# A change to a kernel

A Trainium2 kernel in raw Bass. Each change is traced through the code before it is run; then its result is given, and at the end why.

## The inputs

The reference program's inputs, by name, type and shape:

~~~text
x: float32 [32, 64, 512]
ctx_4096: float32 [32, 64, 512]
mask_1x1xSxS2_ff0: float32 [1, 1, 64, 64]
g_xattn: float32 [1]
g_ffn: float32 [1]
L0_xattn_Wq: float32 [4096, 512]
L0_xattn_Wk: float32 [1024, 512]
L0_xattn_Wv: float32 [1024, 512]
L0_xattn_Wo: float32 [512, 4096]
L0_xattn_q_norm_w: float32 [128]
L0_xattn_k_norm_w: float32 [128]
L0_ffn_gate_w: float32 [16, 512]
L0_ffn_w_gate_up: float32 [16, 256, 512]
L0_ffn_w_down: float32 [16, 512, 128]
L0_ffn_shared_w_gate_up: float32 [1024, 512]
L0_ffn_shared_w_down: float32 [512, 512]
~~~

## The kernel

This version passes the check below. Parts that the changes do not touch are left out, as marked.

~~~python
from contextlib import ExitStack
import numpy as np
import concourse.bass as bass
from concourse import mybir
F32 = mybir.dt.float32
F32R = mybir.dt.float32r
BF16 = mybir.dt.bfloat16
I32 = mybir.dt.int32
U32 = mybir.dt.uint32
ALU = mybir.AluOpType
ACT = mybir.ActivationFunctionType
AX = mybir.AxisListType.X
P = 128
B, S, D = 32, 64, 512
T = B * S
KD = D // P
H, KVH, HD = 32, 8, 128
HG = H // KVH
NT = T // P
CT = 2 * P
NC = T // CT
CB = CT // S
STEPS = KVH * NC
E, EI = 16, 128
SI = 512
NB = (2 * T + E * (P - 1)) // P
# ... lines 27 to 34 left out
def build(nc, x, ctxT, wk, wv, w_att, w_shd, mask, g_x, g_f, q_w, k_w, gate, w_gu, w_dn, out):
    kbuf = nc.dram_tensor("kbuf", [STEPS, P, CT], F32, kind="Internal").ap()
    vbuf = nc.dram_tensor("vbuf", [STEPS, P, CT], F32, kind="Internal").ap()
# ... lines 38 to 41 left out
    v_st = vbuf.rearrange("(g c) p (b t) -> c b p g t", g=KVH, b=2)
    h2_t = h2buf.rearrange("(n p) d -> n p d", p=P)
    y_t = ybuf[0:2 * T].rearrange("(s n p) d -> n p s d", s=2, p=P)
    with ExitStack() as ctx:
        def sb(name, shape, dt=F32, stack=ctx):
            return stack.enter_context(nc.sbuf_tensor(name, shape, dt))
        def sem(name):
            return ctx.enter_context(nc.semaphore(name))
        ident = sb("ident", [P, P])
        mhalf = sb("mhalf", [P, 16])
        maskb = sb("maskb", [P, S])
# ... lines 53 to 76 left out
        with ExitStack() as a:
            W = [[sb(f"w{p}{'hl'[q]}", [P, 4096], F32R, a) for q in range(2)] for p in range(2)]
# ... lines 79 to 96 left out
        with ExitStack() as a:
# ... lines 98 to 100 left out
            vo = sb("vo", [P, KVH * HD], F32, a)
            kn = sb("kn", [P, KVH, HD], F32, a)
            ko = sb("ko", [P, KVH, P], F32, a)
            ksq = sb("ksq", [P, 2, 4, HD], F32, a)
# ... lines 105 to 111 left out
            ve1 = sb("ve1", [P, 1], F32, a)
            rs1 = sb("rs1", [P, 1], F32, a)
        with ExitStack() as a:
            qs = sb("qs", [P, 2, 2 * CB, S], F32, a)
# ... lines 116 to 126 stand in the diff
            ones32 = sb("ones32", [P, 32], F32, a)
            qv = sb("qv", [P, 8], F32, a)
            qr = sb("qr", [P, 8], F32, a)
            mx = sb("mx", [P, 8], F32, a)
# ... lines 131 to 179 left out
        PS = [ctx.enter_context(nc.psum_tensor(f"ps{q}", [P, 512], F32)) for q in range(8)]
        setup_in, ident_ok, pool_const, const_act, const_dve = (
            sem("setup_in"), sem("ident_ok"), sem("pool_const"), sem("const_act"), sem("const_dve"))
        ctx_in, x_in, k_stored, v_stored = sem("ctx_in"), sem("x_in"), sem("k_stored"), sem("v_stored")
        kvw_in = [sem(f"kvw_in{q}") for q in range(len(KV_PIECES))]
        kvw_hi, kvw_lo, ctx_hi, ctx_lo = sem("kvw_hi"), sem("kvw_lo"), sem("ctx_hi"), sem("ctx_lo")
        k_done, k_sq, k_ss, k_var, k_rt, kn_done = (
            sem("k_done"), sem("k_sq"), sem("k_ss"), sem("k_var"), sem("k_rt"), sem("kn_done"))
        v_done, v_evac, kT_done, kT_evac = sem("v_done"), sem("v_evac"), sem("kT_done"), sem("kT_evac")
        ln_st, ln_mv, ln_var, ln_rt, h_done, hT_done, hT_hi, hT_lo = (
# ... lines 190 to 202 stand in the diff
        x3_in, x1_done, st_done, mv_done, var3, rt3, nb_ok, h2_done, h2_act, h2_stored, h2T_done, h2T_hi, h2T_lo = (
            [sem("x3_in0"), sem("x3_in1")], sem("x1_done"), sem("st_done"), sem("mv_done"), sem("var3"), sem("rt3"),
            sem("nb_ok"), sem("h2_done"), sem("h2_act"), [sem(f"h2_stored{q}") for q in range(4)], sem("h2T_done"), sem("h2T_hi"), sem("h2T_lo"))
        shd_in, shd_hi, shd_lo = sem("shd_in"), sem("shd_hi"), sem("shd_lo")
        g_in, g_hi_ok, g_lo_ok, lg_done, lg_evac, lgt_done = (
            sem("g_in"), sem("g_hi_ok"), sem("g_lo_ok"), sem("lg_done"), sem("lg_evac"), sem("lgt_done"))
        tri_ok, rank_out = sem("tri_ok"), sem("rank_out")
        rt_sub, rt_exp, rt_dve, rank_in, rank_done, slot_ok = (
            sem("rt_sub"), sem("rt_exp"), sem("rt_dve"), sem("rank_in"), sem("rank_done"), sem("slot_ok"))
        iota_ok, ohb_ok, ohr_ok, sidx_done, sidx_ok, didx_ok = (
            sem("iota_ok"), sem("ohb_ok"), sem("ohr_ok"), sem("sidx_done"), sem("sidx_ok"), sem("didx_ok"))
        gu_done, sil, act_f, act_hi, act_lo, dn_done, sh_done = (
            sem("gu_done"), sem("sil"), sem("act_f"), sem("act_hi"), sem("act_lo"), sem("dn_done"),
            sem("sh_done"))
        wgu_in, wgu_last, wdn_in = sem("wgu_in"), sem("wgu_last"), sem("wdn_in")
        xg_in, xgT_done, xgT_evac, eg_done, e_sil, e_act, eT_done, eT_evac, ed_done, ye_ok, y_st = (
            [sem(f"xg_in{q}") for q in range(3)], sem("xgT_done"), sem("xgT_evac"), sem("eg_done"),
            sem("e_sil"), sem("e_act"), sem("eT_done"), sem("eT_evac"), sem("ed_done"), sem("ye_ok"),
            [sem("y_st0"), sem("y_st1")])
        y_in, add1, add2, out_st = (
            [sem(f"y_in{q}") for q in range(YT)], sem("add1"), sem("add2"), sem("out_st"))
        y_scaled = sem("y_scaled")
        dve_mark, pool_mark, ones_ok = sem("dve_mark"), sem("pool_mark"), sem("ones_ok")
        ctx_first = [sem("ctx_first0"), sem("ctx_first1")]
# ... lines 227 to 236 left out
        def _(sp):
            for s in (v_stored, k_stored, *h2_stored, wgu_last):
                sp.sem_inc(s, 16)
            def first_context(tt):
                ts = slice(tt * P, (tt + 1) * P)
                sp.dma_start(craw[:, :, ts], ctxT[0][:, :, ts]).then_inc(ctx_first[tt], 16)
            first_context(0)
            for z, (c0, c1) in enumerate(KV_PIECES):
# ... lines 245 to 252 left out
            for j, g in enumerate((g_x, g_f)):
                sp.dma_start(gcol[:, j:j + 1], g.to_broadcast([P, 1])).then_inc(setup_in, 16)
            for j in range(2):
                sp.dma_start(maskb[j * S:(j + 1) * S, :], mask).then_inc(setup_in, 16)
# ... lines 257 to 262 stand in the diff
                        sp.wait_ge(h_done, n)
                    sp.wait_ge(x_in, 16 * (n + 1))
                    sp.dma_start(xt[(n + 1) % 2][:], x[n + 1]).then_inc(x_in, 16)
                if n % 2 == 0 and n + 2 < NT:
                    c = n // 2 + 1
                    sp.wait_ge(ctx_hi, c + 1)
                    sp.wait_ge(ctx_lo, c + 1)
                    sp.dma_start(craw[:], ctxT[c]).then_inc(ctx_in, 16)
                if n == NT - 1:
                    sp.wait_ge(v_done, 2 * (NT - 2))
# ... lines 273 to 279 stand in the diff
                                 w_att[0:NC].rearrange("s p n -> p s n")).then_inc(w0_in, 16)
                sp.wait_ge(v_evac, 2 * n + 4)
                sp.dma_start(v_st[n // 2, n % 2], vo[:].rearrange("p (g t) -> p g t", g=KVH)).then_inc(v_stored, 16)
                sp.wait_ge(kT_evac, 2 * n + 4)
# ... lines 284 to 288 left out
            def next_loads(d, odd, x_tiles=()):
                i = 2 * d + odd
                if odd:
                    sp.wait_ge(s_done, i + 1)
                    load_k(d + 1)
                sp.wait_ge(w_hi, i + 8)
                sp.wait_ge(w_lo, i + 8)
                sp.dma_start(wraw[:], w_att[i + NC]).then_inc(wr_in, 16)
                for n in x_tiles:
# ... lines 298 to 305 stand in the diff
            for t in range(NC - 1):
                next_loads((STEPS - NC) // 2 + t // 2, t % 2, {0: (), 1: (0, 1), 2: ()}.get(t, (2 * t - 4, 2 * t - 3)))
            def store_h2(n):
                sp.wait_ge(*h2_ready(n))
# ... lines 310 to 317 left out
            sp.dma_start(wraw[:], w_att[STEPS - 1 + NC]).then_inc(wr_in, 16)
# ... lines 319 to 372 left out
        def _(pool):
# ... lines 374 to 394 left out
            pool.wait_ge(kvw_lo, len(KV_PIECES))
            pool.memset(accf[:, 4096:8192], 0.0).then_inc(acc_zero, 1)
            pool.wait_ge(hT_lo, NT)
            pool.memset(ones32[:], 1.0).then_inc(acc_zero, 1)
# ... lines 399 to 413 stand in the diff
            def root_of_variance(z):
                n0, n1 = LN2_GROUPS[z]
                pool.wait_ge(var3, z + 1)
# ... lines 417 to 431 stand in the diff
            pool.iota(tokp[:], pattern=[[0, 1]], base=1, channel_multiplier=1,
                      allow_small_or_imprecise_dtypes=True).then_inc(iota_ok, 1)
            pool.iota(iota_r[:], pattern=[[1, P]], base=0, channel_multiplier=0,
                      allow_small_or_imprecise_dtypes=True).then_inc(iota_ok, 1)
# ... lines 436 to 451 left out
            def split_down(z):
                cs = slice(256 * z, 256 * z + 256)
                pool.wait_ge(shd_in, 16)
                pool.sem_inc(pool_mark, 1)
                pool.tensor_copy(dn_hi[:, cs], dn_raw[:, cs]).then_inc(shd_hi, 1)
                pool.wait_ge(shd_hi, z + 1)
                pool.tensor_tensor(dn_lo[:, cs], dn_raw[:, cs], dn_hi[:, cs], ALU.subtract).then_inc(shd_lo, 1)
# ... lines 459 to 468 left out
            for n in range(NT):
                pool.wait_ge(y_scaled, n + 1)
                pool.tensor_tensor(acc[:, n, :], y[n % YT][:, 0, :], acc[:, n, :], ALU.add).then_inc(add1, 1)
        def pv_view(bp, b2):
# ... lines 473 to 484 stand in the diff
            pe.matmul(dst, l_hi, r_lo, start=first, stop=False)
            pe.matmul(dst, l_lo, r_hi, start=False, stop=False)
            return pe.matmul(dst, l_hi, r_hi, start=False, stop=last)
        @block.tensor
        def _(pe):
# ... lines 490 to 493 left out
            pe.sem_inc(ss_done, 1)
            pe.sem_inc(o_done, 1)
            pe.sem_inc(pv_done, 2)
            def kv_half(j, cp, tt, bank=None, first=False):
                for k in range(KD):
                    if j == 0 and bank is not None:
                        pe.wait_ge(kvw_lo, k + 1)
                    if j == 1 and bank is not None and k % 2 == 0:
# ... lines 502 to 504 left out
                    w = slice((j % 2) * 2048 + k * 512, (j % 2) * 2048 + (k + 1) * 512)
                    ts = slice(tt * P, (tt + 1) * P)
                    mm = split_product(pe, PS[j if bank is None else bank][:], c_hi[cp][:, k, ts], c_lo[cp][:, k, ts],
                                       W[j // 2][0][:, w], W[j // 2][1][:, w], k == 0, k == KD - 1)
                return mm
# ... lines 510 to 513 left out
            def values_and_turns(n, cp, tt, bank=4):
                for j in range(2):
                    if j == 1 and isinstance(n, int) and n < 2:
                        pe.wait_ge(kvw_lo, len(KV_PIECES))
                    pe.wait_ge(v_evac, 2 * n + 1 + j)
                    kv_half(2 + j, cp, tt, first=isinstance(n, int) and n == 0).then_inc(v_done, 1)
                pe.wait_ge(h_done, n + 1)
                for k in range(KD):
                    mm = pe.transpose(PS[6][:, k * P:(k + 1) * P], h1[:, k * P:(k + 1) * P], ident[:])
                mm.then_inc(hT_done, 1)
                for j in range(2):
                    pe.wait_ge(kn_done, 2 * n + 3 + j)
                    pe.wait_ge(kT_evac, 2 * n + 1 + j)
                    for q in range(4):
                        mm = pe.transpose(PS[bank + j][:, q * P:(q + 1) * P], kn[:, 4 * j + q, :], ident[:])
                    mm.then_inc(kT_done, 1)
# ... lines 530 to 535 left out
            for j in range(2):
                for tt in range(2):
                    pe.wait_ge(ctx_hi, tt + 1)
                    pe.wait_ge(ctx_lo, tt + 1)
                    kv_half(j, 0, tt, bank=4 * tt + j).then_inc(k_done, 1)
            values_and_turns(0, 0, 0, bank=0)
# ... lines 542 to 546 left out
            def q_head(h, hp, pair, w, ks=range(KD)):
                for k in ks:
                    c0 = k * 512 + (2 * hp + h) * P
                    hc = [hT[:, bass.ds(2 * pair, 2), x_, k, :] for x_ in range(2)]
                    mm = split_product(pe, PS[h][:], w[0][:, c0:c0 + P], w[1][:, c0:c0 + P], hc[0], hc[1],
                                       k == 0, k == KD - 1)
                return mm
            def scores(d, hp):
                j = 2 * d + hp
                pe.wait_ge(q_copy, 2 * j + 2)
                pe.wait_ge(kt_in, 16 * d + 16)
                for b in range(2 * CB):
                    for h in range(2):
                        mm = pe.matmul(PS[3][h * S:(h + 1) * S, b * S:(b + 1) * S], qs[:, h, b], kt[:, b, :],
                                       start=True, stop=True)
                mm.then_inc(s_done, 1)
            def q_sums(j):
                pe.wait_ge(q_sq, 2 * j + 2)
                for r in range(4):
                    s0 = 32 * (r % 2)
                    mm = pe.matmul(PS[2][32 * r:32 * r + 32, 0:256], ones32[:], sq[:, r // 2, :, s0:s0 + 32],
                                   start=True, stop=True)
                mm.then_inc(ss_done, 1)
            def project_out(bp, w_o, heads):
                for h in heads:
                    c0 = 2048 + h * 512
                    lh, ll = (t[:, bp, h].rearrange("p b s -> p (b s)") for t in (ah, al))
                    mm = split_product(pe, PS[6 + bp][:], lh, ll, w_o[0][:, c0:c0 + 512],
                                       w_o[1][:, c0:c0 + 512], h == 0, h == HG - 1)
                if heads[-1] == HG - 1:
                    mm.then_inc(o_done, 1)
            def transpose_probs(i, odd, bank=2):
                for m in range(4):
                    if m % 2 == 0:
                        pe.wait_ge(p_ready, 2 * i + 1 + m // 2)
                    src = pb[:, 2 * m:2 * m + 2, :]
                    dst = PS[bank + m % 2][:, m // 2 * P:(m // 2 + 1) * P] if odd else PS[6][:, m * P:(m + 1) * P]
# ... lines 584 to 603 stand in the diff
                    mm = pe.transpose(PS[bank][:, k * P:(k + 1) * P], h2_tile(n)[:, k * P:(k + 1) * P], ident[:])
                mm.then_inc(h2T_done, 1)
            def gate_up_half(c, it, u, ks=range(KD)):
                for k in ks:
                    c0 = k * 2 * SI + u * SI + it * P
                    mm = split_product(pe, PS[2 * (it % 2) + u][:], W[0][0][:, c0:c0 + P],
                                       W[0][1][:, c0:c0 + P], hT[:, bass.ds(2 * c, 2), 0, k, :],
                                       hT[:, bass.ds(2 * c, 2), 1, k, :], k == 0, k == KD - 1)
                if ks[-1] == KD - 1:
                    mm.then_inc(gu_done, 1)
            def outputs(r, w_before, w_o, o_ready=None):
# ... lines 615 to 618 left out
                pe.wait_ge(pT_evac, 2 * r + 4)
# ... lines 620 to 623 left out
            def step(d, odd, pair_q, w_q, w_before, w_o, q_ready=None, o_ready=None, last=False):
                i = 2 * d + odd
# ... lines 626 to 628 left out
                q_head(0, 1 - odd, pair_q, w_q).then_inc(q_done, 1)
                pe.wait_ge(q_sq, 2 * i + 2)
                q_head(1, 1 - odd, pair_q, w_q, (0, 1))
                if last:
                    pe.wait_ge(ss_turned, i + 1)
# ... lines 634 to 636 left out
                if odd:
                    transpose_probs(i, odd)
                q_head(1, 1 - odd, pair_q, w_q, (2, 3)).then_inc(q_done, 1)
                probs_v(i - 1, 1 - odd)
                if last:
                    pe.wait_ge(h2T_lo, 2)
                scores(d + odd, 1 - odd)
# ... lines 644 to 647 left out
                if not odd:
                    pe.wait_ge(acc_done, 2 * i)
                    transpose_probs(i, odd)
                outputs(i - 1, w_before, w_o, o_ready)
            for k in range(KD):
                pe.wait_ge(w_lo, k + 1)
                mm = q_head(0, 0, 0, W[0], (k,))
            mm.then_inc(q_done, 1)
# ... lines 656 to 659 left out
            def opening():
                for i in range(2):
# ... lines 662 to 665 left out
                    pe.wait_ge(ss_turned, i + 1)
# ... lines 667 to 670 left out
                    else:
                        pe.wait_ge(pT_evac, 2)
# ... lines 673 to 679 left out
                pe.wait_ge(pT_evac, 4)
# ... lines 681 to 686 left out
                pe.wait_ge(ss_turned, 3)
# ... lines 688 to 746 left out
            def logits(c):
# ... lines 748 to 750 left out
                for k in range(KD):
                    for x_ in (1, 0):
                        mm = pe.matmul(PS[7][:], g_hl[:, k, :], hT[:, 2 * c:2 * c + 2, x_, k, :],
                                       start=(k == 0 and x_ == 1), stop=(k == KD - 1 and x_ == 0))
                mm.then_inc(lg_done, 1)
# ... lines 756 to 759 left out
            def down(c, it, tl):
                c0, ts = it * 512, slice(tl * P, (tl + 1) * P)
                parts = [act_part(c, it, x_)[:, ts] for x_ in range(2)]
                return split_product(pe, PS[4 * (c % 2) + tl][:], parts[0], parts[1],
                                     dn_hi[:, c0:c0 + 512], dn_lo[:, c0:c0 + 512], it == 0, it == 3)
            def down_by_slice(c):
                for it in range(1 if c == 0 else 0, 4):
                    pe.wait_ge(act_lo, 4 * c + it + 1)
                    for tl in range(4):
                        if it == 0 and c >= 2:
                            pe.wait_ge(sh_done, 4 * (c - 2) + tl + 1)
                        mm = down(c, it, tl)
                        if it == 3:
                            mm.then_inc(dn_done, 1)
            def down_by_tile(c):
                pe.wait_ge(act_lo, 4 * c + 4)
                for tl in range(4):
                    pe.wait_ge(sh_done, 4 * (c - 2) + tl + 1)
                    for it in range(4):
                        mm = down(c, it, tl)
                    mm.then_inc(dn_done, 1)
# ... lines 781 to 794 left out
            for n in range(NT):
                mm = pe.transpose(PS[4 + n // 8][:, n % 8 * 3 * E:(n % 8 + 1) * 3 * E], lgT[:, n * P:(n + 1) * P],
                                  ident[0:3 * E, 0:3 * E])
            mm.then_inc(lgt_done, 1)
# ... lines 799 to 806 left out
            for n in range(NT):
                mm = pe.matmul(PS[7][:, 0:E], onesb[:], rab[:, n, :], start=(n == 0), stop=(n == NT - 1))
            mm.then_inc(rank_done, 1)
# ... lines 810 to 813 left out
            for s in range(2):
                pe.wait_ge(ohr_ok, s + 1)
                for n in range(NT):
                    mm = pe.matmul(PS[7][:, 0:2 * NB], ohr[:, s, n, :], ohb[:, s, n].rearrange("p v b -> p (v b)"),
                                   start=(s == 0 and n == 0), stop=(s == 1 and n == NT - 1))
            mm.then_inc(sidx_done, 1)
            for it in range(3):
                gate_up(3, it)
            def expert_T(b, rounds, j):
                pe.wait_ge(xg_in[j % 3], 16 * rounds + 16 * (j // 3) + 16)
                for k in range(KD):
                    mm = pe.transpose(PS[j % 2][:, k * P:(k + 1) * P], xg[j % 3][:, k * P:(k + 1) * P], ident[:])
                mm.then_inc(xgT_done, 1)
            def expert_gate_up(b, q, e, ks):
                for k in ks:
                    mm = pe.matmul(PS[2 + q][:, 0:2 * EI], xgT[q][:, k, :],
                                   wgu[:, bass.ds(e, 1), k * 2 * EI:(k + 1) * 2 * EI].rearrange("p a n -> p (a n)"),
                                   start=(k == 0), stop=(k == KD - 1))
                if ks[-1] == KD - 1:
                    mm.then_inc(eg_done, 1)
# ... lines 834 to 857 left out
            def expert_step(b, six, j, early=False):
                q = j % 2
                if not isinstance(b, int) or b + 2 < NB:
# ... lines 861 to 897 left out
        def _(act):
            act.sem_inc(v_evac, 2)
            act.sem_inc(kT_evac, 2)
            act.sem_inc(a_hi, 4)
            def first_context(tt):
                ts = slice(tt * P, (tt + 1) * P)
                act.wait_ge(ctx_first[tt], 16)
                act.copy(c_hi[0][:, :, ts], craw[:, :, ts]).then_inc(ctx_hi, 1)
            first_context(0)
            for z, (c0, c1) in enumerate(KV_PIECES):
# ... lines 908 to 910 left out
                act.copy(W[c0 // 4096][0][:, c0 % 4096:c0 % 4096 + c1 - c0], accf[:, c0:c1]).then_inc(kvw_hi, 1)
            def split_first(slices):
                for z in slices:
                    act.copy(W[0][0][:, z * 512:(z + 1) * 512], accf[:, z * 512:(z + 1) * 512]).then_inc(w_hi, 1)
            def key_squares(count, j, bank):
                act.wait_ge(k_done, count)
                act.activation(ksq[:, j].rearrange("p g d -> p (g d)"), PS[bank][:], ACT.Square).then_inc(k_sq, 1)
            def kv_tile(c, n, cp, tt, n_last=False, squares_first=False, bank=4):
                if tt == 1 and not n_last:
                    act.wait_ge(ctx_in, 16 * c + 16)
                    act.copy(c_hi[1 - cp][:], craw[:]).then_inc(ctx_hi, 1)
# ... lines 922 to 929 left out
                for j in range(2):
                    act.wait_ge(v_done, 2 * n + 1 + j)
                    act.copy(vo[:, j * 512:(j + 1) * 512], PS[2 + j][:]).then_inc(v_evac, 1)
                act.wait_ge(hT_done, n + 1)
                act.copy(hT[:, bass.ds(c, 1), 0, :, tt * P:(tt + 1) * P].rearrange("p a k t -> p (a k) t"),
                         PS[6][:].rearrange("p (k t) -> p k t", k=KD)).then_inc(hT_hi, 1)
                act.wait_ge(k_stored, 16 * n + 16)
                for j in range(2):
                    act.wait_ge(kT_done, 2 * n + 1 + j)
                    act.activation(ko[:, 4 * j:4 * j + 4, :].rearrange("p g t -> p (g t)"), PS[bank + j][:],
# ... lines 940 to 948 left out
            kv_tile(0, 0, 0, 0, squares_first=True, bank=0)
# ... lines 950 to 960 left out
            def q_out(h, j):
                act.wait_ge(q_done, 2 * j + 1 + h)
                act.copy(qs[:, h].rearrange("p b s -> p (b s)"), PS[h][:]).then_inc(q_copy, 1)
# ... lines 964 to 967 left out
                for hp in range(2):
                    act.wait_ge(s_sub, 2 * j + 1 + hp)
                    act.activation(pb[:, CB * hp:CB * hp + CB, :], pb[:, CB * hp:CB * hp + CB, :], ACT.Exp).then_inc(
                        s_exp, 1)
# ... lines 972 to 985 stand in the diff
                    act.wait_ge(a_lo, 4 * i + 6)
                for b2 in range(2):
                    act.wait_ge(pv_done, 2 * i + 3 + b2)
                    act.copy(ah[:, bp, :, b2, :], pv_view(bp, b2)).then_inc(a_hi, 1)
            def split_slice(i, w, sl):
                act.wait_ge(wr_in, 16 * i + 16)
                act.copy(w[0][:, bass.ds(sl * 512, 512)] if not isinstance(sl, int) else
                         w[0][:, sl * 512:(sl + 1) * 512], wraw[:]).then_inc(w_hi, 1)
            def act_step(d, odd, w, sl):
                i = 2 * d + odd
                act.wait_ge(s_done, i + 1)
# ... lines 997 to 1008 stand in the diff
            def act_group(d0, p, t0=0):
                with act.Fori(t0, NC // 2) as t:
                    for odd in range(2):
                        act_step(d0 + t, odd, W[1 - p], 2 * t + odd)
            act.wait_ge(s_done, 1)
            q_out(0, 1)
            squares(0, 1)
# ... lines 1016 to 1022 stand in the diff
            squares(0, 2)
# ... lines 1024 to 1030 stand in the diff
            squares(0, 3)
            a_hi_tile(0, 0)
            exps(2)
            a_hi_tile(0, 1)
# ... lines 1035 to 1041 stand in the diff
            act_step(1, 1, W[1], 3)
            act_group(0, 0, 2)
            with act.Fori(0, KVH // 2 - 1) as gg:
                for p in range(2):
                    act_group(NC // 2 + NC * gg + NC // 2 * p, 1 - p)
            act.wait_ge(g_in, 16)
            act.wait_ge(const_dve, 2)
            act.copy(g_hl[:, :, 0:E], graw[:].rearrange("p (k e) -> p k e", k=KD)).then_inc(g_hi_ok, 1)
# ... lines 1050 to 1056 left out
            def h2T_out(n, bank):
                act.wait_ge(h2T_done, n + 1)
                act.copy(hT[:, n // 2, 0, :, (n % 2) * P:(n % 2 + 1) * P],
                         PS[bank][:].rearrange("p (k t) -> p k t", k=KD)).then_inc(h2T_hi, 1)
# ... lines 1061 to 1065 left out
            def logits_out(c):
                act.wait_ge(lg_done, c + 1)
                act.copy(lgT[:, c * 512:(c + 1) * 512], PS[7][0:3 * E, :]).then_inc(lg_evac, 1)
            for t in range(NC - 3):
                act_step((STEPS - NC + t) // 2, t % 2, W[0], t)
            i = STEPS - 3
# ... lines 1072 to 1078 stand in the diff
            a_hi_tile(i - 1, 1)
            split_slice(i, W[0], NC - 3)
            exps(i + 1)
            for n in range(4):
# ... lines 1083 to 1088 left out
            h2T_out(1, 3)
            q_out(1, i + 1)
            squares(1, i + 1)
            a_hi_tile(i - 1, 0)
# ... lines 1093 to 1103 stand in the diff
            a_hi_tile(i + 1, 0)
            normalise(4)
            a_hi_tile(i + 1, 1)
            normalise(6)
# ... lines 1108 to 1125 left out
            def xT_out(b, q):
                act.wait_ge(xgT_done, b + 1)
                act.copy(xgT[q][:].rearrange("p k t -> p (k t)"), PS[q][:]).then_inc(xgT_evac, 1)
# ... lines 1129 to 1141 left out
            def act_block(b, q):
                if not isinstance(b, int) or b + 2 < NB:
# ... lines 1144 to 1150 left out
            def act_round(c, it):
                act.copy(act_part(c, it, 0), act_raw[:, PLACE[c], it * 512:(it + 1) * 512]).then_inc(act_hi, 1)
# ... lines 1153 to 1164 left out
        def _(dve):
            dve.sem_inc(kn_done, 2)
            dve.sem_inc(a_lo, 4)
            dve.sem_inc(acc_done, 3)
            dve.sem_inc(act_f, 2)
            dve.sem_inc(ye_ok, 2)
            def first_context(tt):
                ts = slice(tt * P, (tt + 1) * P)
                dve.wait_ge(ctx_hi, tt + 1)
                dve.tensor_tensor(c_lo[0][:, :, ts], craw[:, :, ts], c_hi[0][:, :, ts],
                                  ALU.subtract).then_inc(ctx_lo, 1)
            first_context(0)
            def row_statistics(n, tt):
# ... lines 1178 to 1180 left out
                dve.sem_inc(dve_mark, 1)
# ... lines 1182 to 1184 left out
            def normalise_rows(n, tt):
                dve.wait_ge(ln_rt, n + 1)
                dve.tensor_scalar(h1[:], xt[tt][:], mv1[:, 0:1], rs1[:, 0:1], ALU.subtract,
                                  ALU.mult).then_inc(h_done, 1)
            for z, (c0, c1) in enumerate(KV_PIECES):
# ... lines 1190 to 1192 left out
                cs = slice(c0 % 4096, c0 % 4096 + c1 - c0)
                dve.tensor_tensor(W[c0 // 4096][1][:, cs], accf[:, c0:c1], W[c0 // 4096][0][:, cs],
                                  ALU.subtract).then_inc(kvw_lo, 1)
# ... lines 1196 to 1198 left out
            def rest_first(slices):
                for z in slices:
                    dve.wait_ge(w_hi, z + 1)
                    cs = slice(z * 512, (z + 1) * 512)
                    dve.tensor_tensor(W[0][1][:, cs], accf[:, cs], W[0][0][:, cs], ALU.subtract).then_inc(w_lo, 1)
            def key_variances(n):
# ... lines 1205 to 1208 left out
                dve.tensor_scalar(kv_[:], kss[:], 1.0 / HD, EPS, ALU.mult, ALU.add).then_inc(k_var, 1)
            def normalise_keys(n, bank=0):
                dve.wait_ge(k_rt, n + 1)
                for j in range(2):
                    dve.tensor_tensor(kn[:, 4 * j:4 * j + 4, :],
                                      PS[bank + j][:].rearrange("p (g d) -> p g d", d=HD),
                                      kr[:, 4 * j:4 * j + 4].unsqueeze(2).to_broadcast([P, 4, HD]),
                                      ALU.mult).then_inc(kn_done, 1)
            def context_rest(c, cp):
                dve.wait_ge(ctx_hi, c + 3)
                dve.tensor_tensor(c_lo[1 - cp][:], craw[:], c_hi[1 - cp][:], ALU.subtract).then_inc(ctx_lo, 1)
# ... lines 1220 to 1229 left out
            def turned_rest(c, n, tt):
                dve.wait_ge(hT_hi, n + 1)
                ts = slice(tt * P, (tt + 1) * P)
                dve.tensor_tensor(hT[:, bass.ds(c, 1), 1, :, ts].rearrange("p a k t -> p (a k) t"),
                                  PS[6][:].rearrange("p (k t) -> p k t", k=KD),
                                  hT[:, bass.ds(c, 1), 0, :, ts].rearrange("p a k t -> p (a k) t"),
                                  ALU.subtract).then_inc(hT_lo, 1)
# ... lines 1237 to 1246 left out
            normalise_keys(1, bank=4)
# ... lines 1248 to 1256 left out
            def add_out(count, bp, tile):
                dve.wait_ge(o_done, count)
                dst = accf[:, bass.ds(tile * D, D)] if not isinstance(tile, int) else \
                    accf[:, tile * D:(tile + 1) * D]
                dve.tensor_tensor(dst, PS[6 + bp][:], dst, ALU.add).then_inc(acc_done, 1)
            def a_rest(i, bp):
                for b2 in range(2):
                    dve.wait_ge(a_hi, 4 * i + 5 + 2 * bp + b2)
                    dve.tensor_tensor(al[:, bp, :, b2, :], pv_view(bp, b2), ah[:, bp, :, b2, :],
                                      ALU.subtract).then_inc(a_lo, 1)
            def softmax(j, *meanwhile):
                per_row = lambda t: t[:].unsqueeze(2).to_broadcast([P, 8, S])
                dve.wait_ge(ss_done, j + 2)
                dve.transpose(sst[:].rearrange("p b r -> p (b r)"), PS[2][:, 0:256]).then_inc(ss_turned, 1)
                dve.wait_ge(ss_turned, j + 1)
                dve.tensor_scalar(qv[:], sst[:, :, 0], HD * EPS, None, ALU.add).then_inc(q_var, 1)
                half = lambda t, hp: t[:, CB * hp:CB * hp + CB, :]
                half_row = lambda t, hp: t[:, CB * hp:CB * hp + CB].unsqueeze(2).to_broadcast([P, CB, S])
                if meanwhile:
# ... lines 1276 to 1281 stand in the diff
                    meanwhile[2]()
                dve.wait_ge(s_scaled, j + 1)
                dve.tensor_tensor(pb[:], pb[:], maskb[:].unsqueeze(1).to_broadcast([P, 8, S]),
                                  ALU.add).then_inc(s_masked, 1)
                dve.wait_ge(s_masked, j + 1)
                dve.tensor_reduce(mx[:], pb[:], AX, ALU.max).then_inc(s_max, 1)
                dve.wait_ge(s_max, j + 1)
                for hp in range(2):
                    dve.tensor_tensor(half(pb, hp), half(pb, hp), half_row(mx, hp), ALU.subtract).then_inc(s_sub, 1)
                if len(meanwhile) > 1:
                    meanwhile[1]()
                dve.wait_ge(s_exp, 2 * j + 2)
                dve.tensor_reduce(sm[:], pb[:], AX, ALU.add).then_inc(s_sum, 1)
                dve.wait_ge(s_sum, j + 1)
                dve.reciprocal(rc[:], sm[:]).then_inc(s_rcp, 1)
# ... lines 1297 to 1310 stand in the diff
                dve.tensor_tensor(w[1][:, ws], wraw[:], w[0][:, ws], ALU.subtract).then_inc(w_lo, 1)
            def residual(n, b):
                row = acc[:, n, :] if isinstance(n, int) else acc[:, bass.ds(n, 1), :].rearrange("p a d -> p (a d)")
                st = st3[:, n, :] if isinstance(n, int) else st3[:, bass.ds(n, 1), :].rearrange("p a d -> p (a d)")
                dve.wait_ge(x3_in[b], 8 * (n - b) + 16)
                dve.scalar_tensor_tensor(out=row, in0=row, scalar=tg[:, 0:1], in1=xt3[b][:],
                                         op0=ALU.mult, op1=ALU.add).then_inc(x1_done, 1)
                dve.wait_ge(x1_done, n + 1)
# ... lines 1319 to 1334 stand in the diff
                    add_out(2 * i, 0, tile)
                softmax(i + 1, while_root, while_exp)
                slice_lo(i, w, sl)
            rest_first(range(4, 8))
            softmax(0)
# ... lines 1340 to 1348 stand in the diff
                add_out(2, 0, 0)
                dve_step(1, 0, W[1], 2, 1, 2)
                dve_step(1, 1, W[1], 3, 3, 4)
            def group(d0, p, first=False):
# ... lines 1353 to 1369 left out
            dve.tensor_tensor(g_hl[:, :, 2 * E:3 * E], graw[:].rearrange("p (k e) -> p k e", k=KD), g_hl[:, :, 0:E],
                              ALU.subtract).then_inc(g_lo_ok, 1)
# ... lines 1372 to 1385 left out
            def normalise(n):
# ... lines 1387 to 1389 left out
                dve.tensor_scalar(h2_tile(n), acc[:, n, :], mv3[:, n, 0:1], rs3[:, n:n + 1], ALU.subtract,
                                  ALU.mult).then_inc(h2_done, 1)
            def shift(z):
                ts = slice(*LN2_GROUPS[z])
# ... lines 1394 to 1396 left out
            def h2T_rest(n, bank):
                dve.wait_ge(h2T_hi, n + 1)
                part = [hT[:, n // 2, x_, :, (n % 2) * P:(n % 2 + 1) * P] for x_ in range(2)]
                dve.tensor_tensor(part[1], PS[bank][:].rearrange("p (k t) -> p k t", k=KD), part[0],
                                  ALU.subtract).then_inc(h2T_lo, 1)
            def shared_in(c, it):
                dve.wait_ge(sil, 4 * c + it + 1)
                dve.wait_ge(gu_done, 8 * c + 2 * it + 2)
                cs = slice(it * 512, (it + 1) * 512)
# ... lines 1406 to 1412 stand in the diff
            residual(6, 0)
            def while_root():
                add_out(2 * i - 1, 1, 7)
                a_rest(i - 1, 1)
# ... lines 1417 to 1419 left out
            softmax(i + 1, while_root, while_exp)
            slice_lo(i, W[0], NC - 3)
            i = STEPS - 2
            h2T_rest(0, 2)
            h2T_rest(1, 3)
            residual(7, 1)
# ... lines 1426 to 1432 stand in the diff
                h2T_rest(2, 0)
                h2T_rest(3, 1)
                add_out(2 * i, 0, 10)
            def behind_scale():
                a_rest(i - 1, 1)
            softmax(i + 1, while_root, while_exp, behind_scale)
# ... lines 1439 to 1445 stand in the diff
            residual(9, 1)
            shift(1)
            residual(10, 0)
            add_out(2 * i, 0, 12)
            a_rest(i, 0)
            residual(11, 1)
            add_out(2 * i + 1, 1, 13)
            a_rest(i, 1)
# ... lines 1454 to 1496 left out
            for z in range(2):
                part = ra[:, 8 * z:8 * z + 8, :]
                both = PS[4 + z][:, 0:8 * 3 * E].rearrange("p (n e) -> p n e", e=3 * E)
                link(dve.tensor_copy(part, both[:, :, 2 * E:3 * E]))
                link(dve.tensor_tensor(part, both[:, :, 0:E], part, ALU.add))
            link(dve.tensor_reduce(rsm[:], ra[:], AX, ALU.max))
            dve.tensor_tensor(ra[:], ra[:], over_e(rsm[:]), ALU.subtract).then_inc(rt_sub, 1)
# ... lines 1504 to 1518 left out
            for s, oh in enumerate((oh1, oh2)):
# ... lines 1520 to 1531 left out
            link(dve.tensor_tensor(stb[:], endb[:], nbk[:], ALU.subtract))
            link(dve.tensor_scalar(stb[:], stb[:], float(P), None, ALU.mult))
            link(dve.tensor_tensor(ra[:], ra[:], over_n(stb[:]), ALU.add))
            for s, oh in enumerate((oh1, oh2)):
# ... lines 1536 to 1540 left out
            link(dve.tensor_tensor(slf[:], slf[:], slr[:], ALU.subtract))
# ... lines 1542 to 1581 left out
            def dve_block(b, q, first=False):
                dve.wait_ge(eT_done, b + 1)
                dve.tensor_copy(acteT[:], PS[4][:, 0:P]).then_inc(eT_evac, 1)
                if not isinstance(b, int) or b + 1 < NB:
# ... lines 1586 to 1595 left out
            def act_rest(c, its=range(4)):
                for it in its:
                    k = 4 * c + it
                    dve.wait_ge(act_hi, k + 1)
                    dve.tensor_tensor(act_part(c, it, 1), act_raw[:, PLACE[c], it * 512:(it + 1) * 512],
                                      act_part(c, it, 0), ALU.subtract).then_inc(act_lo, 1)
# ... lines 1602 to 1625 left out
def kernel(**inputs):
# ... lines 1627 to 1630 left out
    pt = np.ascontiguousarray
    def by_k(w):
        return w.reshape(w.shape[0], KD, P).transpose(2, 1, 0)
    def halves(w):
        return pt(by_k(w).reshape(P, KD, 2, 512).transpose(0, 2, 1, 3).reshape(P, 4096))
    wq = a["L0_xattn_Wq"].reshape(KVH, HG * HD, KD, P).transpose(0, 3, 2, 1).reshape(KVH, P, 2048)
    wo = a["L0_xattn_Wo"].reshape(D, KVH, HG, HD).transpose(1, 3, 2, 0).reshape(KVH, P, 2048)
# ... lines 1638 to 1640 left out
    arrays = {
        "x": pt(a["x"].reshape(NT, P, D)),
        "ctxT": pt(a["ctx_4096"].reshape(NC, CT, KD, P).transpose(0, 3, 2, 1)),
        "wk": halves(a["L0_xattn_Wk"]),
        "wv": halves(a["L0_xattn_Wv"]),
        "w_att": pt(w_att),
        "w_shd": pt(a["L0_ffn_shared_w_down"].reshape(D, SI // P, P).transpose(2, 1, 0).reshape(P, 2048)),
        "mask": pt(a["mask_1x1xSxS2_ff0"].reshape(S, S)),
        "g_x": pt(a["g_xattn"].reshape(1, 1)),
        "g_f": pt(a["g_ffn"].reshape(1, 1)),
        "q_w": pt(a["L0_xattn_q_norm_w"].reshape(HD, 1)),
        "k_w": pt(a["L0_xattn_k_norm_w"].reshape(HD, 1)),
        "gate": pt(by_k(a["L0_ffn_gate_w"]).reshape(P, KD * E)),
        "w_gu": pt(a["L0_ffn_w_gate_up"].reshape(E, 2 * EI, KD, P).transpose(0, 3, 2, 1).reshape(E, P, KD * 2 * EI)),
        "w_dn": pt(a["L0_ffn_w_down"].transpose(0, 2, 1)),
# ... lines 1656 to 1662 left out
    return np.asarray(r.results[0]["out_0"]).reshape(B, S, D)
~~~

## The check

Each version is built for the chip and then run in the instruction-level simulator with its race detector on. The run must end, and the outputs must be finite and agree with the reference within bounds. A version can fail by a data race, a semaphore race, a deadlock, NaN or inf, wrong values, a read of memory that it has not written, or a refusal by the build. The simulator fills memory that was never written with NaN and refuses most reads of bytes that still belong to an earlier tile.

## Change 1, to the kernel above

~~~diff
--- before.py
+++ after.py
@@ -116,11 +116,11 @@
             sq = sb("sq", [P, 2, 2 * CB, S], F32, a)
             pb = sb("pb", [P, 8, S], F32, a)
             sst = sb("sst", [P, 8, 32], F32, a)
-            v_hi = sb("vth", [P, 2, HD], F32R, a)
+            vt_odd = sb("vt1", [P, 2, HD], F32, a)
             kt = sb("kt", [P, 2 * CB, S], F32, a)
-            vt = sb("vt", [P, 2, HD], F32, a)
-            vhl = [v_hi, sb("vtl", [P, 2, HD], F32R, a)]
-            pt = [sb(f"pt{'hl'[q]}", [P, 4, HG * S], F32R, a) for q in range(2)]
+            vt = [sb("vt0", [P, 2, HD], F32, a), vt_odd]
+            pt = sb("pt", [P, 4, HG * S], F32, a)
+            sb("staged_values", [P, 1280], F32, a)
             ah = sb("ah", [P, 2, HG, 2, S], F32R, a)
             al = sb("al", [P, 2, HG, 2, S], F32R, a)
             wraw = sb("wraw", [P, 512], F32, a)
@@ -190,13 +190,13 @@
             sem("ln_st"), sem("ln_mv"), sem("ln_var"), sem("ln_rt"), sem("h_done"), sem("hT_done"),
             sem("hT_hi"), sem("hT_lo"))
         w0_in, w_hi, w_lo, acc_zero = sem("w0_in"), sem("w_hi"), sem("w_lo"), sem("acc_zero")
-        wr_in, kt_in, vt_in = sem("wr_in"), sem("kt_in"), sem("vt_in")
+        wr_in, kt_in, vt_in = sem("wr_in"), sem("kt_in"), [sem("vt_in0"), sem("vt_in1")]
         q_done, q_copy, q_sq, ss_done, q_var, q_rt = (
             sem("q_done"), sem("q_copy"), sem("q_sq"), sem("ss_done"), sem("q_var"), sem("q_rt"))
         s_done, s_scaled, s_masked, s_max, s_sub, s_exp, s_sum, s_rcp, p_ready = (
             sem("s_done"), sem("s_scaled"), sem("s_masked"), sem("s_max"), sem("s_sub"), sem("s_exp"),
             sem("s_sum"), sem("s_rcp"), sem("p_ready"))
-        ss_turned, v_split, pT_hi = sem("ss_turned"), sem("v_split"), sem("pT_hi")
+        ss_turned = sem("ss_turned")
         pT_done, pT_evac, pv_done, a_hi, a_lo, o_done, acc_done = (
             sem("pT_done"), sem("pT_evac"), sem("pv_done"), sem("a_hi"), sem("a_lo"), sem("o_done"),
             sem("acc_done"))
@@ -257,6 +257,8 @@
             def load_k(d):
                 sp.dma_start(kt[:].rearrange("p (c b) t -> p c (b t)", c=2),
                              k_pair[d]).then_inc(kt_in, 16)
+            def load_v(i, q):
+                sp.dma_start(vt[q][:].rearrange("p b t -> p (b t)"), vbuf[i]).then_inc(vt_in[q], 16)
             for n in range(NT):
                 if n + 1 < NT:
                     if n >= 1:
@@ -273,7 +275,7 @@
                     sp.wait_ge(k_stored, 16 * 4 + 16)
                     load_k(0)
                     sp.wait_ge(v_stored, 16 * 2 + 16)
-                    sp.dma_start(vt[:].rearrange("p b t -> p (b t)"), vbuf[0]).then_inc(vt_in, 16)
+                    load_v(0, 0)
                 if n == 1:
                     sp.wait_ge(kvw_lo, 6)
                     sp.dma_start(accf[:, 0:4096].rearrange("p (s n) -> p s n", s=NC),
@@ -298,8 +300,8 @@
                     if n >= 2:
                         sp.wait_ge(x1_done, n - 1)
                     sp.dma_start(xt3[n % 2][:], x[n]).then_inc(x3_in[n % 2], 16)
-                sp.wait_ge(v_split, 2 * i + 2)
-                sp.dma_start(vt[:].rearrange("p b t -> p (b t)"), vbuf[i + 1]).then_inc(vt_in, 16)
+                sp.wait_ge(pv_done, 2 * i + 2)
+                load_v(i + 1, 1 - odd)
             with sp.Fori(0, (STEPS - NC) // 2) as d:
                 for odd in range(2):
                     next_loads(d, odd)
@@ -399,15 +401,7 @@
             def inverse_root(j):
                 pool.wait_ge(q_var, j + 1)
                 pool.tensor_tensor(qr[:], qv[:], mhalf[:, 0:8], ALU.pow).then_inc(q_rt, 1)
-            def split_v(j):
-                pool.wait_ge(vt_in, 16 * j + 16)
-                pool.wait_ge(pv_done, 2 * j + 2)
-                pool.sem_inc(pool_mark, 1)
-                pool.tensor_copy(vhl[0][:], vt[:]).then_inc(v_split, 1)
-                pool.wait_ge(v_split, 2 * j + 1)
-                pool.tensor_tensor(vhl[1][:], vt[:], vhl[0][:], ALU.subtract).then_inc(v_split, 1)
             inverse_root(0)
-            split_v(0)
             pool.wait_ge(w_hi, 8)
             pool.wait_ge(w_lo, 8)
             pool.memset(accf[:, 0:4096], 0.0).then_inc(acc_zero, 1)
@@ -417,15 +411,11 @@
                 pool.tensor_tensor(rs3[:, n0:n1], ve3[:, n0:n1], mhalf[:, 0:n1 - n0], ALU.pow).then_inc(rt3, 1)
             inverse_root(1)
             inverse_root(2)
-            split_v(1)
-            split_v(2)
             with pool.Fori(3, STEPS - 2) as j:
                 inverse_root(j)
-                split_v(j)
             root_of_variance(0)
             for j in (STEPS - 2, STEPS - 1):
                 inverse_root(j)
-                split_v(j)
             for z in range(1, len(LN2_GROUPS)):
                 root_of_variance(z)
             pool.wait_ge(rank_in, 1)
@@ -473,12 +463,12 @@
             return PS[4 + b2][:, bp * 256:(bp + 1) * 256].rearrange("p (h s) -> p h s", s=S)
         def pT_odd(q, bank=2):
             return PS[bank + q][:, 0:2 * P].rearrange("p (m n) -> p m n", m=2)
-        def pt_odd(x_, q):
-            return pt[x_][:].rearrange("p (m q) n -> p m q n", q=2)[:, :, q, P:2 * P]
+        def pt_odd(q):
+            return pt[:].rearrange("p (m q) n -> p m q n", q=2)[:, :, q, P:2 * P]
         def pT_even():
             return PS[6][:].rearrange("p (m n) -> p m n", m=4)
-        def pt_even(x_):
-            return pt[x_][:, :, 0:P]
+        def pt_even():
+            return pt[:, :, 0:P]
         def act_part(c, it, x_):
             return act_first[:, x_, :] if c == it == 0 else act_hl[:, c, it, x_, :]
         def split_product(pe, dst, l_hi, l_lo, r_hi, r_lo, first, last):
@@ -584,20 +574,18 @@
                     mm = pe.transpose(dst, src.rearrange("p b s -> p (b s)"), ident[:])
                 mm.then_inc(pT_done, 1)
             def probs_v(r, part):
-                pe.wait_ge(v_split, 2 * r + 2)
+                pe.wait_ge(vt_in[part], 8 * (r - part) + 16)
                 pe.wait_ge(a_hi, 4 * r + 4)
                 pe.wait_ge(a_lo, 4 * r + 4)
                 for bp in range(2):
                     if part == 0:
-                        pe.wait_ge(pT_hi, 2 * r + 3 + bp)
                         pe.wait_ge(pT_evac, 2 * r + 3 + bp)
-                    for z, (v_part, p_part) in enumerate(((0, 1), (1, 0), (0, 0))):
-                        for b2 in range(2):
-                            rows = slice(b2 * S, (b2 + 1) * S)
-                            mm = pe.matmul(PS[4 + b2][:, bp * 256:(bp + 1) * 256], vhl[v_part][rows, bp, :],
-                                           pt[p_part][rows, 2 * part + bp, :], start=(z == 0), stop=(z == 2))
-                            if bp == 1 and z == 2:
-                                mm.then_inc(pv_done, 1)
+                    for b2 in range(2):
+                        rows = slice(b2 * S, (b2 + 1) * S)
+                        mm = pe.matmul(PS[4 + b2][:, bp * 256:(bp + 1) * 256], vt[part][rows, bp, :],
+                                       pt[rows, 2 * part + bp, :], start=True, stop=True)
+                        if bp == 1:
+                            mm.then_inc(pv_done, 1)
             def transpose_h2(n, bank):
                 pe.wait_ge(*h2_ready(n))
                 for k in range(KD):
@@ -972,14 +960,14 @@
             for h in range(2):
                 q_out(h, 0)
                 squares(h, 0)
-            def probs_hi(i, odd, bank=2):
+            def probs_out(i, odd, bank=2):
                 act.wait_ge(pT_done, i + 1)
                 if odd:
                     for q in range(2):
-                        act.copy(pt_odd(0, q), pT_odd(q, bank)).then_inc(pT_hi, 1)
+                        act.copy(pt_odd(q), pT_odd(q, bank)).then_inc(pT_evac, 1)
                 else:
                     act.wait_ge(pv_done, 2 * i + 2)
-                    act.copy(pt_even(0), pT_even()).then_inc(pT_hi, 2)
+                    act.copy(pt_even(), pT_even()).then_inc(pT_evac, 2)
             def a_hi_tile(i, bp):
                 if bp == 1:
                     act.wait_ge(o_done, 2 * i + 1)
@@ -997,12 +985,12 @@
                 q_out(0, i + 1)
                 squares(0, i + 1)
                 if odd:
-                    probs_hi(i, 1)
+                    probs_out(i, 1)
                 q_out(1, i + 1)
                 squares(1, i + 1)
                 a_hi_tile(i - 1, 0)
                 if not odd:
-                    probs_hi(i, 0)
+                    probs_out(i, 0)
                 a_hi_tile(i - 1, 1)
                 split_slice(i, w, sl)
                 exps(i + 1)
@@ -1016,7 +1004,7 @@
             q_out(1, 1)
             exps(0)
             squares(1, 1)
-            probs_hi(0, 0)
+            probs_out(0, 0)
             split_slice(0, W[1], 0)
             act.wait_ge(s_done, 2)
             q_out(0, 2)
@@ -1024,7 +1012,7 @@
             exps(1)
             q_out(1, 2)
             squares(1, 2)
-            probs_hi(1, 1, 6)
+            probs_out(1, 1, 6)
             split_slice(1, W[1], 1)
             act.wait_ge(s_done, 3)
             q_out(0, 3)
@@ -1035,7 +1023,7 @@
             q_out(1, 3)
             squares(1, 3)
             a_hi_tile(1, 0)
-            probs_hi(2, 0)
+            probs_out(2, 0)
             a_hi_tile(1, 1)
             split_slice(2, W[1], 2)
             exps(3)
@@ -1072,7 +1060,7 @@
             act.wait_ge(s_done, i + 1)
             q_out(0, i + 1)
             squares(0, i + 1)
-            probs_hi(i, 1)
+            probs_out(i, 1)
             q_out(1, i + 1)
             squares(1, i + 1)
             a_hi_tile(i - 1, 0)
@@ -1093,11 +1081,11 @@
             split_slice(i, W[0], NC - 2)
             h2T_out(2, 0)
             h2T_out(3, 1)
-            probs_hi(i, 0)
+            probs_out(i, 0)
             a_hi_tile(i - 1, 1)
             exps(i + 1)
             split_slice(i + 1, W[0], NC - 1)
-            probs_hi(i + 1, 1)
+            probs_out(i + 1, 1)
             a_hi_tile(i, 0)
             a_hi_tile(i, 1)
             silu_shared(0, 0)
@@ -1276,6 +1264,8 @@
                     meanwhile[0]()
                 dve.wait_ge(q_rt, j + 1)
                 dve.wait_ge(s_done, j + 1)
+                if not isinstance(j, int) or j > 0:
+                    dve.wait_ge(pT_done, j)
                 dve.tensor_tensor(pb[:], PS[3][:].rearrange("p (b s) -> p b s", s=S), per_row(qr),
                                   ALU.mult).then_inc(s_scaled, 1)
                 if len(meanwhile) > 2:
@@ -1297,14 +1287,6 @@
                 dve.wait_ge(s_rcp, j + 1)
                 for hp in range(2):
                     dve.tensor_tensor(half(pb, hp), half(pb, hp), half_row(rc, hp), ALU.mult).then_inc(p_ready, 1)
-            def probs_lo(i, odd, bank=2):
-                if odd:
-                    for q in range(2):
-                        dve.wait_ge(pT_hi, 2 * i + 1 + q)
-                        dve.tensor_tensor(pt_odd(1, q), pT_odd(q, bank), pt_odd(0, q), ALU.subtract).then_inc(pT_evac, 1)
-                else:
-                    dve.wait_ge(pT_hi, 2 * i + 2)
-                    dve.tensor_tensor(pt_even(1), pT_even(), pt_even(0), ALU.subtract).then_inc(pT_evac, 2)
             def slice_lo(i, w, sl):
                 dve.wait_ge(w_hi, i + 9)
                 ws = bass.ds(sl * 512, 512) if not isinstance(sl, int) else slice(sl * 512, (sl + 1) * 512)
@@ -1319,16 +1301,12 @@
                 dve.bn_stats(st, row).then_inc(st_done, 1)
             def dve_step(d, odd, w, sl, tile_before, tile, complete=(None, None)):
                 i = 2 * d + odd
-                if odd:
-                    probs_lo(i, 1)
                 if complete[0] is not None:
                     residual(complete[0], 1)
                 a_rest(i - 1, 0)
                 if complete[1] is not None:
                     residual(complete[1], 0)
                 def while_root():
-                    if not odd:
-                        probs_lo(i, 0)
                     add_out(2 * i - 1, 1, tile_before)
                     a_rest(i - 1, 1)
                 def while_exp():
@@ -1340,9 +1318,9 @@
             dve.wait_ge(v_stored, 16 * NT + 16)
             dve.wait_ge(k_stored, 16 * NT + 16)
             def opening():
-                softmax(1, lambda: probs_lo(0, 0), lambda: None)
+                softmax(1)
                 slice_lo(0, W[1], 0)
-                softmax(2, lambda: probs_lo(1, 1, 6), lambda: a_rest(0, 0))
+                softmax(2, lambda: None, lambda: a_rest(0, 0))
                 a_rest(0, 1)
                 slice_lo(1, W[1], 1)
                 dve.wait_ge(acc_zero, 3)
@@ -1406,7 +1384,6 @@
                 gate = sgt[0][:] if c else pb[:].rearrange("p b s -> p (b s)")
                 dve.tensor_tensor(act_raw[:, PLACE[c], cs], PS[2 * (it % 2) + 1][:], gate, ALU.mult).then_inc(act_f, 1)
             i = STEPS - 3
-            probs_lo(i, 1)
             statistics(0)
             residual(5, 1)
             a_rest(i - 1, 0)
@@ -1426,7 +1403,6 @@
             a_rest(i - 1, 0)
             def while_root():
                 slice_lo(i, W[0], NC - 2)
-                probs_lo(i, 0)
                 residual(8, 0)
                 add_out(2 * i - 1, 1, 9)
             def while_exp():
@@ -1439,7 +1415,6 @@
             i = STEPS - 1
             add_out(2 * i - 1, 1, 11)
             slice_lo(i, W[0], NC - 1)
-            probs_lo(i, 1)
             a_rest(i - 1, 0)
             a_rest(i - 1, 1)
             statistics(1)
~~~

### Trace

1. Diff in order.
 - SBUF: `vth`, `vt`, `vtl` and the two `pt` halves become `vt1`, `vt0`, one F32 `pt`, and an unused `staged_values`.
 - Semaphores: `vt_in` becomes a pair; `v_split` and `pT_hi` go.
 - SP: `load_v(i, q)`; in `next_loads` the wait moves from `v_split` to `pv_done`.
 - Pool: `split_v` and its calls go.
 - Views `pt_odd` and `pt_even` lose the part index.
 - PE: `probs_v` makes one F32 product per (bp, b2) into PS[4+b2].
 - ACT: `probs_hi` becomes `probs_out` and increments `pT_evac`.
 - DVE: `softmax` gains `wait_ge(pT_done, j)`; `probs_lo` and its calls go.

2. Space. Old words per partition: 256+256+256+2·1024 = 2816. New: 256+256+1024+1280 = 2816. `kt` still follows one 256-word tensor, and `ah` starts where it did. `vt1` takes the slot of `vth`, `vt0` that of the old `vt`, and `pt` that of `vtl` plus the first 768 words of the old high half. Semaphores fall by one. Space is closed.

3. Operands. `pe.matmul(PS[4 + b2][:, bp*256:...], vt[part][rows, bp, :], pt[rows, 2*part+bp, :], start=True, stop=True)`: both are F32, K = 64, M = 128, N = 256, so 1 KiB of one bank. `scores` already multiplies F32 by F32. bp = 1 with `start=True` clears the bank's written bits; the Trainium skill's PSUM page states that only bits are cleared, not data, so the bp = 0 columns stay, and nothing accumulates on them later. The two row halves write different banks: b2 = 0 bank 4, b2 = 1 bank 5, so the row-tile warning of that page is not met.

4. `vt` slots. r = 0: `load_v(0, 0)`, and the wait on `vt_in[0]` is 8·0+16 = 16. r = 1: i = 0, `load_v(1, 1)`, wait on `vt_in[1]` 8·(1−1)+16 = 16. Middle r = 31: part 1, wait 8·30+16 = 256 = 16·16, and v(31) is the 16th load of slot 1. Last r = 63: 8·62+16 = 512 = 16·32. Loads end at i = 62, which brings v(63). Each slot has its own semaphore and one load in flight, so no early count can mix.

5. Does a load overwrite values still being read? Before v(i+1), SP waits `pv_done` 2i+2. The count starts at 2 and each `probs_v` adds two (bp = 1, b2 = 0 and 1), so after `probs_v(r)` it is 2r+4; 2i+2 means `probs_v(i−1)` is complete, the last reader of that slot. For i = 0 the wait passes at once and the slot is unread. Could SP now hang? The removed `split_v(i)` itself waited for `pv_done` 2i+2 before giving `v_split`, so SP waits for no more than before.

6. `vt1` is now written by a DMA for i = 0, where `vth` was written by Pool after `q_var` of step 0. The earlier scope (`vo`, `kn`, `ko`, contexts) may lie under it. Can the load land on bytes of the key/value phase still in use? SP has passed `sp.wait_ge(v_evac, 2 * n + 4)` and the `kT_evac` one for n = 15, count 34. With 2 initial, that is all 16 tiles, so the last value products and key transposes have run and context, `h1` and `kn` are finished with. DVE's waits on the last stores from `vo` and `ko` stand after `softmax(0)`, while the former Pool write to this same slot depended only on `q_var` of step 0; the passing version thus shows the slot is not under `vo` or `ko`, unless an unseen line ordered it. Full layout lines are left out.

7. Is vbuf[1] in DRAM by then? It holds tiles 2 and 3. `vo` is a single buffer, so an overwrite for tile 15 needs earlier stores complete, and SP's wait on `v_evac` 34 follows that; the exact ACT wait is among lines left out. Chunk 7 (tiles 14, 15) is loaded at i = 6 after `pv_done` 14, which depends on `a_lo` from DVE after `dve.wait_ge(v_stored, 16 * NT + 16)`. Closed on the printed part.

8. `pT_evac`. Formerly DVE, now ACT: 2 per step, total 2i+2. Even: one copy adds 2. Odd: two copies add 1 each, q = 0 first. `probs_v(r, 0)` waits 2r+3 for bp = 0: step r+1 with q = 0 is out, and index 0 is (m 0, q 0). bp = 1 waits 2r+4 and reads index 1, q = 1. part 1 reads 2 and 3, written before by the same two copies. `outputs(r)` waits 2r+4 before PS[6] is overwritten: the evacuation of step r+1, which ACT signals on completing its read. PS[3] is rewritten by `scores` after `probs_v` saw both.

9. `pt` is single as before. `probs_out(i, 0)` waits `pv_done` 2i+2, so `probs_v(i−1)` is finished; odd copies come later on ACT, with only columns 128 to 255, last read by `probs_v(i−2)`. For i = 2: count 6, `probs_v(1)` done. No read is overtaken.

10. `pv_done` order. `a_hi_tile` reads bank 4+b2 after 2i+3+b2. New order within bp = 1: b2 = 0 gives 2i+3 with both bp of bank 4 complete (the Trainium skill's TensorE page: matmuls complete in program order), then bank 5. The writes before are gated by `a_hi` and `a_lo` 4r+4, meaning all four pieces of r−1. No bank meets two engines.

11. `pb`. `probs_lo` used to keep DVE behind the transposes. Now `softmax(j)` waits `pT_done` j, steps 0..j−1, before the first write of `pb`. j = 0 skips; j = 1 needs 1; j = 63 needs 63. Can PE be stuck? An even transpose waits `acc_done` 2i, and the old `probs_lo(i, 0)` stood before `add_out(2i−1)`, so that count is reached without later DVE work. `add_out` and `a_rest` in `while_root` come earlier still than the new wait. In the tail, `silu_shared` on ACT follows `probs_out(i + 1, 1)`, which waits for `pT_done`.

12. Pool without `split_v`. `inverse_root(j)` follows `q_var` j+1, which DVE gives after its multiply with the old `qr` was awaited through `s_scaled`. `memset(accf[:, 0:4096])` keeps its `w_hi` and `w_lo` waits. Tail buffers over these slots: PE is now the reader and gives `pv_done`.

13. Weighing. No fault follows. The riskiest new access is the early DMA into `vt1`, held by the SP waits on `v_evac` and `kT_evac` 34; next is `pb`, held by `pT_done` j. Values should be at least as exact, as the products are full F32. Remaining doubt lies in the unseen layout and tail lines. The forecast is that the version passes.

Verdict before the run: it passes the check (chance of passing: 87 in 100).

### Result

The version passed the check. It also gave the right result on a Trainium2 chip.

## Why change 1 passed

A near version failed with a data race:

~~~text
RaceCondition: Single-core race (core 0)
WRITE(ones32) without proper synchronization with prior op READ(ko) that updates k_stored to 272, but this WRITE only waited on k_stored >= 240. The prior op is SDMA packets on HWDGE queue of SP (qSPDynamicHW) engines 0,1,2,3,4,5,6,7,8,9,10,11,12,13,14,15 (#74 on engine 0).
Prior Instruction I-212 :  SP DMACopy wait:S[kT_evac]>=34 out=[dt.float32@kbuf_set+229504:[[256, 128], [262144, 8], [1, 128]]] in=[dt.float32@ko_set:[[1024, 128], [128, 8], [1, 128]]] queue=qSPDynamicHW mode=Copy oob_is_err=True cce_op=AluOpType.bypass single_packet=False ant_dge_precooked=True  update:S[k_stored]+=16
[cut]
~~~

From that version to this one:

~~~diff
--- before.py
+++ after.py
@@ -121,4 +121,5 @@
             vt = [sb("vt0", [P, 2, HD], F32, a), vt_odd]
             pt = sb("pt", [P, 4, HG * S], F32, a)
+            sb("staged_values", [P, 1280], F32, a)
             ah = sb("ah", [P, 2, HG, 2, S], F32R, a)
             al = sb("al", [P, 2, HG, 2, S], F32R, a)
@@ -1264,4 +1265,6 @@
                 dve.wait_ge(q_rt, j + 1)
                 dve.wait_ge(s_done, j + 1)
+                if not isinstance(j, int) or j > 0:
+                    dve.wait_ge(pT_done, j)
                 dve.tensor_tensor(pb[:], PS[3][:].rearrange("p (b s) -> p b s", s=S), per_row(qr),
                                   ALU.mult).then_inc(s_scaled, 1)
~~~

The easiest break was the placement of the tensors after `pt`. The diff drops 2816 words (`vth`, `vt`, `vtl`, two `pt` halves) and adds 256 + 256 + 1024 = 1536. The missing 1280 words, 5120 bytes per partition, are exactly `sb("staged_values", [P, 1280], F32, a)`. Nothing printed reads or writes that tensor; it keeps `ah` and all that follows, `ones32` included, at the passing kernel's addresses.

The near version lacks it, so those tensors move down 5120 bytes. Its message names WRITE(ones32) against the READ(ko) of I-212, the last key store, which ends `k_stored` at 16 + 16·16 = 272. Before `pool.memset(ones32[:], 1.0)` Pool waits `hT_lo` NT. Behind that stands ACT's `hT_hi` of tile 15, issued before ACT's own `k_stored` wait for that tile; the last one passed is tile 14's, 16·14 + 16 = 240, the message's number. The passing kernel has the same memset and waits; there the different address protected it.

The rule, from the message: a compute write over bytes a DMA reads must be ordered after that DMA's completion, for instance by a wait for its full count. The Trainium skill's DMA page agrees that only the full increment shows completion.

The near version also lacks `dve.wait_ge(pT_done, j)`. On an even step `scores` precedes `transpose_probs`, so `s_done` alone does not protect `pb`. That hazard is likely without the line, but not run by itself.

The trace in hindsight. Step 2 decided it: 2816 words on both sides, so `ah` "starts where it did". The trace used that only to close space; it never followed `ones32` to `ko`, and step 13 named the `vt1` load as the riskiest access. Step 11 did close the `pb` risk with `pT_done`.

Step 6 is false in "depended only on `q_var` of step 0". `split_v(0)` also had `pool.wait_ge(vt_in, 16 * j + 16)`, and Pool had earlier passed `pool.wait_ge(hT_lo, NT)`. Its conclusion that the slot is not under `vo` or `ko` leaned on the passing version and on left-out layout lines. Step 7 left an ACT wait unseen.

The simulator pass settles those doubts for its race detector; the separate chip run shows only a right result there.

To carry over. When buffers that share scoped SBUF space shrink, recompute where each later tensor lands and check its first write against DMAs still reading the earlier scope; an apparently unused tensor may be what holds that layout.
